# A change to a kernel

A Trainium2 kernel in raw Bass. Each change is traced through the code before it is run; then its result is given, and at the end why.

## The inputs

From the reference program:

~~~python
kernel_name = 'mk_adj_resnorm_d2_adj_r2_625ab3'
~~~

The reference program's inputs, by name, type and shape:

~~~text
x: float32 [8, 1024, 256]
adj: float32 [8, 1024, 1024]
L0_gnn_W1: float32 [512, 256]
L0_gnn_b1: float32 [512]
L0_gnn_gamma: float32 [512]
L0_gnn_beta: float32 [512]
L0_gnn_W2: float32 [256, 512]
L0_gnn_b2: float32 [256]
L1_gnn_W: float32 [256, 512]
~~~

## The kernel

This version passes the check below. Parts that the changes do not touch are left out, as marked.

~~~python
from contextlib import ExitStack
import concourse.bass as bass
from concourse import mybir
F32 = mybir.dt.float32
F32R = mybir.dt.float32r
BF16 = mybir.dt.bfloat16
ALU = mybir.AluOpType
ACT = mybir.ActivationFunctionType
P = 128
NORM_EPS = 1e-5
DEG_EPS = 1e-6
TINY = 1.1754944e-38
PRODUCT_BANKS = {
    "S1": (0, 1, 2, 3, 4, 5, 0, 1),
    "S2": (2, 3, 4, 5),
    "P": (0, 1, 2, 0, 1, 2, 0, 1),
    "Q": (3, 4, 5, 3, 4, 5, 3, 4),
    "S3": (0, 1, 2, 5, 3, 4, 0, 1),
    "S4": (2, 5, 3, 4, 0, 1, 2, 5),
    "V": (3, 4, 0, 1, 3, 4, 0, 1),
    "L": (2, 5, 3, 4, 0, 1, 4, 5),
}
TRANSPOSE_BANKS = (6, 7)
N_BANKS = 8
GROUP = 2
SECOND_CHUNK = {0: (0, 1, 2), 1: (3, 4), 2: (5, 6), 3: (7,)}
LAG_T = 3
LAG_Q = 4
H_SLOTS = 4
DN_LAG = 3
def graph_net(nc, x, adj, W1, b1, gamma, beta, W2, b2, WL, out):
    B, C, D = x.shape
    DH = W1.shape[0]
    NT = C // P
    ND = D // P
    NH = DH // P
    CH = 512
    NCH = C // CH
    assert NCH == 2 and NT == 8 and ND == 2 and NH == 4
    Q = 32
    NB = P // Q
    RB = C // NB
    assert RB == Q * NT
    DP = D + 2
    YP = 2 * D + 1
    W_FILLS = 3
    W2_TURN, W1_TURN, WL_TURN = 0, 2, 4
    BW2_BANK = 5
    def adj_turn(c):
        return c + min(c + 1, W_FILLS)
    setup_fills = [0, 0, 0, 0, 0, 1, W_FILLS + NT, W_FILLS + NT]
    setup_empties = [1, 1, 1, 1, 1, 1, W_FILLS + NT, W_FILLS + NT]
    IN_0, IN_B = 16, 16 * NB
    OUT_0, OUT_B = 16 * (NT // 2), 16 * NB * (NT // 2)
    bank_of, nth = {}, {}
# ... lines 56 to 88 left out
    with ctx:
        at = [(nc.sbuf_base + 63) // 64 * 64]
        def place(name, shape, dt, offset=None):
            n = 4 if dt != BF16 else 2
            for d in shape[1:]:
                n *= d
            if offset is None:
                offset = at[0]
                at[0] += (n + 63) // 64 * 64
            return nc.alloc_sbuf_tensor_at(name, shape, dt, offset=offset), offset, offset + (n + 63) // 64 * 64
        raw, raw_at, _ = place("raw", [P, NT, C], F32)
        H, _, _ = place("H", [P, NT, C], F32R)
        adjT, _, _ = place("adjT", [P, NT, C], F32)
        HT, HT_at, _ = place("HT", [P, NT, C], F32R)
        x_hi, _, _ = place("x_hi", [P, NT, DP], F32R)
        x_lo, _, _ = place("x_lo", [P, NT, D], F32R)
        m_hi, m_hi_at, _ = place("m_hi", [P, NT, D], F32R)
        m_lo, _, _ = place("m_lo", [P, NT, D], F32R)
        x_in, _, _ = place("x_in", [P, NT, D], F32)
        xres, _, _ = place("xres", [P, NT, D], F32)
        w_row, _, _ = place("w_row", [P, C], F32)
        W1T, _, _ = place("W1T", [P, ND, DH], F32)
        gW2T, _, _ = place("gW2T", [P, NH, D], F32)
        WLT, _, _ = place("WLT", [P, ND, 2 * D], F32)
        b1_row, _, _ = place("b1_row", [P, DH], F32)
        b2_row, _, _ = place("b2_row", [P, D], F32)
        bW2_row, _, _ = place("bW2_row", [P, D], F32)
        x1T, _, _ = place("x1T", [P, 2, ND, P], F32)
        q_f32, q_at, _ = place("q_f32", [P, 2, D], F32)
        o_f32, _, _ = place("o_f32", [P, 2, D], F32)
        ident, _, _ = place("ident", [P, P], F32)
        small, _, _ = place("small", [P, 20, NT], F32)
        zT, _, nxt = place("zT", [P, ND, C], F32, raw_at)
        hrow, _, nxt = place("hrow", [P, H_SLOTS, DH], F32, nxt)
        xnT, _, _ = place("xnT", [P, 2, NH, P], F32, nxt)
        adjB, _, _ = place("adjB", [P, NT, NB, RB], F32, raw_at)
        yv, _, _ = place("yv", [P, NT, YP], F32, HT_at)
        unread, _, _ = place("unread", [P, C], F32, q_at)
        W1n, _, nxt = place("W1n", [P, NH, D], F32, m_hi_at)
        W2n, _, nxt = place("W2n", [P, ND, DH], F32, nxt)
        WLn, _, nxt = place("WLn", [P, ND, 2 * D], F32, nxt)
        W2T, _, _ = place("W2T", [P, NH, D], F32, nxt)
        beta_wide, _, _ = place("beta_wide", [P, NH, P], F32, HT_at)
        def col(n):
            return small[:, n, :]
        (dn, dn_pos, dn_safe, dn_inv, rDn, be_safe, rBe, deg_safe, rdeg, std_h, rstd_h, std_1, rstd_1,
         std_o, rstd_o, gb) = (col(n) for n in range(16))
        gamma_c, beta_c, eps_c = gb[:, 0:NH], gb[:, NH:2 * NH], small[:, 16, 0:1]
        stats, _, _ = place("stats", [P, 3, NT, 6], F32)
        mv, _, _ = place("mv", [P, 3, NT, 2], F32)
        assert NT >= 2 * NH and at[0] <= nc.sbuf_usable_end, (at[0], nc.sbuf_usable_end)
        banks = [ctx.enter_context(nc.psum_tensor(f"bank{n}", [P, 512], F32)) for n in range(N_BANKS)]
        def sem(name):
            return ctx.enter_context(nc.semaphore(name))
        bank_full = [sem(f"bank_full{n}") for n in range(N_BANKS)]
        bank_empty = [sem(f"bank_empty{n}") for n in range(N_BANKS)]
# ... lines 145 to 147 left out
        x_loaded, w_loaded, W2_loaded, W1_loaded, WL_loaded, rows_loaded, bias_loaded, table_loaded = (
            sem(n) for n in ("x_loaded", "w_loaded", "W2_loaded", "W1_loaded", "WL_loaded",
                              "rows_loaded", "bias_loaded",
                              "table_loaded"))
# ... lines 152 to 157 left out
        be_done, rBe_ready, m_hi_done = (sem(n) for n in ("be_done", "rBe_ready", "m_hi_done"))
        relu_done = sem("relu_done")
        deg_done, rdeg_done, o_done, sum_done = (sem(n) for n in ("deg_done", "rdeg_done", "o_done", "sum_done"))
        norms = ("h", "1", "o")
        stats_done = sem("stats_done")
        var_done = {n: sem(f"var_done_{n}") for n in norms}
        std_done = {n: sem(f"std_done_{n}") for n in norms}
        rstd_done = {n: sem(f"rstd_done_{n}") for n in norms}
        normed = {n: sem(f"normed_{n}") for n in norms}
        W2T_scaled, beta_wide_done = sem("W2T_scaled"), sem("beta_wide_done")
        out_stored = sem("out_stored")
        def bank(stage, tile):
            return banks[bank_of[stage, tile]]
        def full(stage, tile, b):
            n = bank_of[stage, tile]
            return bank_full[n], b * fills[n] + (setup_fills[n] + nth[stage, tile] + 1)
        def emptied(stage, tile, b):
            n = bank_of[stage, tile]
            return bank_empty[n], b * fills[n] + (setup_empties[n] + nth[stage, tile] + 1)
        def free(stage, tile, b):
            n = bank_of[stage, tile]
            return bank_empty[n], b * fills[n] + (setup_empties[n] + nth[stage, tile])
        def fills_bank(ins, stage, tile):
            ins.then_inc(bank_full[bank_of[stage, tile]], 1)
        def empties_bank(ins, stage, tile):
            ins.then_inc(bank_empty[bank_of[stage, tile]], 1)
        def over_graphs(eng, graph):
            with eng.Fori(0, B - 1) as b:
                graph(b, True)
            graph(B - 1, False)
        block = ctx.enter_context(nc.Block())
        @block.sync
        def _(sp):
# ... lines 191 to 196 left out
            def load_first_rows(j):
                sp.dma_start(raw[:, 2 * j:2 * j + 2, :],
                             adj[0, 2 * j * P:(2 * j + 2) * P, :].rearrange("(t p) e -> p t e", p=P))\
                  .then_inc(raw_loaded[j], 16)
# ... lines 201 to 205 left out
            def load_x(b):
                for a in range(NB):
                    sp.dma_start(x_in[a * Q:(a + 1) * Q, :, :],
                                 x[b, a * RB:(a + 1) * RB, :].rearrange("(t r) d -> r t d", r=Q)).then_inc(x_loaded, 16)
            def load_w(b):
                sp.dma_start(w_row[:, :], adj[b, 0, :].partition_broadcast(P)).then_inc(w_loaded, 16)
            sp.dma_start(W2n[:, :, :], W2.rearrange("(t p) d -> p t d", p=P)).then_inc(W2_loaded, 16)
            sp.dma_start(x_in[:, :, :], x[0, :, :].rearrange("(t p) d -> p t d", p=P)).then_inc(x_loaded, 16)
            load_first_rows(0)
            sp.dma_start(W1n[:, :, :], W1.rearrange("(t p) d -> p t d", p=P)).then_inc(W1_loaded, 16)
            sp.dma_start(WLn[:, :, :], WL.rearrange("(t p) d -> p t d", p=P)).then_inc(WL_loaded, 16)
            load_first_rows(1)
            load_first_rows(2)
            load_w(0)
            load_first_rows(3)
            sp.dma_start(b1_row[:, :], b1.partition_broadcast(P)).then_inc(bias_loaded, 16)
            sp.dma_start(b2_row[:, :], b2.partition_broadcast(P)).then_inc(bias_loaded, 16)
            def graph(b, more, first):
                if more:
                    sp.wait_ge(dn_ready, b * NT + NT)
                    load_w(b + 1)
                    sp.wait_ge(xb_ready, b * NT + NT)
                    sp.wait_ge(x_split, b * NT + NT)
                    load_x(b + 1)
                    sp.wait_ge(*full("Q", NT - 1, b))
                    load_graph(b + 1)
                    for t in range(NT):
                        sp.wait_ge(H_ready, (b + 1) * NT + t + 1)
                        sp.wait_ge(dn_ready, (b + 1) * NT + t + 1)
                        load_adjB(b + 1, t)
                for j in range(NT // 2):
                    sp.wait_ge(normed["o"], b * NT + 2 * j + 2)
                    if first:
                        sp.dma_start(out[b, 2 * j * P:(2 * j + 2) * P, :].rearrange("(t p) d -> p t d", p=P),
                                     xres[:, 2 * j:2 * j + 2, :]).then_inc(out_stored, 16)
                    else:
                        for a in range(NB):
                            sp.dma_start(out[b, a * RB + 2 * j * Q:a * RB + (2 * j + 2) * Q, :]
                                         .rearrange("(t r) d -> r t d", r=Q),
                                         xres[a * Q:(a + 1) * Q, 2 * j:2 * j + 2, :]).then_inc(out_stored, 16)
# ... lines 246 to 273 left out
            def graph(b, more):
                for i in range(NT):
                    pool.wait_ge(q_hi_done, b * NT + i + 1)
                    nc.gpsimd.tensor_tensor(x_lo[:, i, :], q_f32[:, i % 2, :], x_hi[:, i, 0:D].bitcast(F32),
                                            ALU.subtract).then_inc(q_split, 1)
                if more:
                    split_x(b + 1)
                    pool.wait_ge(out_stored, b * OUT_B + OUT_0)
                    residual(b + 1)
            over_graphs(pool, graph)
        @block.scalar
        def _(act):
            act.dma_start(beta_c, beta.rearrange("(k p) -> p k", p=P), allow_slow_non_contiguous=True)\
               .then_inc(rows_loaded, 16)
            act.dma_start(gamma_c, gamma.rearrange("(k p) -> p k", p=P), allow_slow_non_contiguous=True)\
               .then_inc(rows_loaded, 16)
            act.wait_ge(eps_ready, 1)
            nc.scalar.activation(small[:, 17, 0:1], eps_c, ACT.Sqrt).then_inc(table_loaded, 1)
            def split_x_hi(b):
                act.wait_ge(x_loaded, b * IN_B + IN_0)
                nc.scalar.activation(x_hi[:, :, 0:D], x_in[:, :, :], ACT.Copy).then_inc(x_hi_done, 1)
            def split_first_x_hi():
                act.wait_ge(x_loaded, IN_0)
                nc.scalar.activation(x_hi[:, 0:NT // 2, 0:D], x_in[:, 0:NT // 2, :], ACT.Copy).then_inc(x_hi_half, 1)
                nc.scalar.activation(x_hi[:, NT // 2:NT, 0:D], x_in[:, NT // 2:NT, :], ACT.Copy)\
                  .then_inc(x_hi_done, 1)
            def take_weights(turn, targets):
                for tb, target in zip(TRANSPOSE_BANKS, targets):
                    act.wait_ge(bank_full[tb], turn + 1)
                    nc.scalar.activation(target, banks[tb][:, :], ACT.Copy).then_inc(bank_empty[tb], 1)
            take_weights(W2_TURN, [W2T[:, 2 * k:2 * k + 2, :].rearrange("p k o -> p (k o)") for k in range(NH // 2)])
            split_first_x_hi()
            def take_m_hi(stage, e, b, n):
                act.wait_ge(*full(stage, e, b))
                act.wait_ge(rBe_ready, b * NT + (e + 1 if stage == "S1" else NT))
                nc.scalar.activation(m_hi[:, e, :], bank(stage, e)[:, 0:D], ACT.Identity, scale=rBe[:, e:e + 1])\
                  .then_inc(m_hi_done, 1)
            def root(norm, which, std, i, b):
                act.wait_ge(var_done[norm], b * NT + i + 1)
                nc.scalar.activation(std[:, i:i + 1], mv[:, which, i, 1:2], ACT.Sqrt, bias=eps_c)\
                  .then_inc(std_done[norm], 1)
            def take_adjT(c):
                for half in range(2):
                    tb = TRANSPOSE_BANKS[half]
                    act.wait_ge(bank_full[tb], adj_turn(c) + 1)
                    nc.scalar.activation(adjT[:, half * 4:half * 4 + 4, c * P:(c + 1) * P],
                                         banks[tb][:, :].rearrange("p (k c) -> p k c", c=P), ACT.Copy)\
                      .then_inc(bank_empty[tb], 1)
            for c in range(NT - 1):
                take_adjT(c)
                if c == 0:
                    take_weights(W1_TURN, [W1T[:, d, :] for d in range(ND)])
                if c == 1:
                    take_weights(WL_TURN, [WLT[:, d, :] for d in range(ND)])
            take_m_hi("S1", 0, 0, 0)
            take_m_hi("S1", 1, 0, 1)
            take_adjT(NT - 1)
            for e in range(2, NT):
                take_m_hi("S1", e, 0, e)
            def graph(b, more):
                def take_zT(ch):
                    for d in range(ND):
                        act.wait_ge(*full("S2", ch * ND + d, b))
                        act.wait_ge(HT_ready, b * NT + NT)
                        act.wait_ge(dn_ready, b * NT + NT)
                        empties_bank(nc.scalar.activation(zT[:, d, ch * CH:(ch + 1) * CH],
                                                          bank("S2", ch * ND + d)[:, :], ACT.Copy), "S2", ch * ND + d)
                take_zT(0)
                for s in range(NT + LAG_Q):
                    if s < NT:
                        act.wait_ge(*emptied("P", s, b))
                        nc.scalar.activation(hrow[:, s % H_SLOTS, :], hrow[:, s % H_SLOTS, :], ACT.Relu)\
                          .then_inc(relu_done, 1)
                    if s == max(SECOND_CHUNK) - 1:
                        take_zT(1)
                    if 0 <= s - LAG_T < NT:
                        i = s - LAG_T
                        act.wait_ge(*full("TH", i, b))
                        empties_bank(nc.scalar.activation(xnT[:, i % 2, :, :].rearrange("p k c -> p (k c)"),
                                                          bank("TH", i)[:, :], ACT.Copy), "TH", i)
                    if s < NT:
                        root("h", 0, std_h, s, b)
                    if s >= LAG_Q:
                        i = s - LAG_Q
                        act.wait_ge(*emptied("Q", i, b))
                        nc.scalar.activation(x_hi[:, i, 0:D], q_f32[:, i % 2, :], ACT.Copy).then_inc(q_hi_done, 1)
                for e in range(NT):
                    take_m_hi("S3", e, b, NT + e)
                if more:
                    split_x_hi(b + 1)
                def take_x1T(i):
                    act.wait_ge(*full("TX", i, b))
                    empties_bank(nc.scalar.activation(x1T[:, i % 2, :, :].rearrange("p k c -> p (k c)"),
                                                      bank("TX", i)[:, 0:D], ACT.Copy), "TX", i)
                for i in range(NT - 2):
                    root("1", 1, std_1, i, b)
                take_x1T(0)
                take_x1T(1)
                root("1", 1, std_1, NT - 2, b)
                root("1", 1, std_1, NT - 1, b)
                for i in range(NT):
                    act.wait_ge(*full("V", i, b))
                    empties_bank(nc.scalar.activation(yv[:, i, 0:2 * D], bank("V", i)[:, :], ACT.Copy), "V", i)
                    if i + 2 < NT:
                        take_x1T(i + 2)
                for i in range(NT):
                    root("o", 2, std_o, i, b)
                if more:
                    for e in range(NT):
                        take_m_hi("S1", e, b + 1, e)
            over_graphs(act, graph)
        @block.vector
        def _(dve):
            def build_first_H(c):
                dve.wait_ge(raw_loaded[c // 2], IN_0)
                nc.vector.tensor_scalar(H[:, c, :], raw[:, c, :], 0.0, None, ALU.not_equal).then_inc(H_ready, 1)
# ... lines 390 to 394 left out
            def sum_Dn(c, b):
                dve.wait_ge(raw_loaded[c // 2], b * IN_B + IN_0)
                if c == 0:
                    dve.wait_ge(w_loaded, b * 16 + 16)
                else:
                    dve.wait_ge(dn_ready, b * NT + c)
                nc.vector.scalar_tensor_tensor(out=unread[:, :], in0=raw[:, c, :], scalar=0.0, in1=w_row[:, :],
                                               op0=ALU.not_equal, op1=ALU.mult,
                                               accum_out=dn[:, c:c + 1]).then_inc(dn_ready, 1)
            def build_rDn(b):
                dve.wait_ge(dn_ready, b * NT + NT)
                nc.vector.tensor_scalar(dn_pos, dn, 0.0, None, ALU.is_gt).then_inc(rDn_part, 1)
                nc.vector.tensor_scalar(dn_safe, dn, TINY, None, ALU.max).then_inc(rDn_part, 1)
                dve.wait_ge(rDn_part, b * 3 + 2)
                nc.vector.reciprocal(dn_inv, dn_safe).then_inc(rDn_part, 1)
                dve.wait_ge(rDn_part, b * 3 + 3)
                nc.vector.tensor_tensor(rDn, dn_inv, dn_pos, ALU.mult).then_inc(rDn_ready, 1)
            def inverse_root(norm, std, rstd, i, b):
                dve.wait_ge(std_done[norm], b * NT + i + 1)
                nc.vector.reciprocal(rstd[:, i:i + 1], std[:, i:i + 1]).then_inc(rstd_done[norm], 1)
            def centre(norm, which, rows, rstd, i, b):
                dve.wait_ge(rstd_done[norm], b * NT + i + 1)
                nc.vector.tensor_scalar(rows, rows, mv[:, which, i, 0:1], rstd[:, i:i + 1],
                                        ALU.subtract, ALU.mult).then_inc(normed[norm], 1)
            def moments(norm, which, src, i, b):
                nc.vector.bn_stats(stats[:, which, i, :], src)
                dve.drain()
                nc.vector.bn_aggr(mv[:, which, i, :], stats[:, which, i, :]).then_inc(var_done[norm], 1)
            def take_m_lo(stage, e, b, n):
                dve.wait_ge(m_hi_done, b * (2 * NT) + (n + 1))
                empties_bank(nc.vector.scalar_tensor_tensor(
                    out=m_lo[:, e, :], in0=bank(stage, e)[:, 0:D], scalar=rBe[:, e:e + 1],
                    in1=m_hi[:, e, :].bitcast(F32), op0=ALU.mult, op1=ALU.subtract), stage, e)
            def build_HT_columns(c):
                for tb in TRANSPOSE_BANKS:
                    dve.wait_ge(bank_empty[tb], adj_turn(c) + 1)
                nc.vector.tensor_scalar(HT[:, :, c * P:(c + 1) * P], adjT[:, :, c * P:(c + 1) * P], 0.0, None,
                                        ALU.not_equal).then_inc(HT_ready, 1)
# ... lines 433 to 436 left out
            def build_HT_rows(k, b):
                dve.wait_ge(adjT_ready, (b - 1) * NT + NT)
                nc.vector.tensor_scalar(HT[:, k, :], adjT[:, k, :], 0.0, None, ALU.not_equal).then_inc(HT_ready, 1)
            for n in range(BW2_BANK):
                nc.vector.memset(banks[n][:, 0:1], 0.0).then_inc(bank_empty[n], 1)
            dve.wait_ge(rows_loaded, 16 * 2)
            for k in range(NH):
                nc.vector.tensor_copy(beta_wide[:, k, :], beta_c[:, k:k + 1].to_broadcast([P, P]))\
                  .then_inc(beta_wide_done, 1)
            def scale_W2T():
                for n in range(NH // 2):
                    dve.wait_ge(bank_empty[TRANSPOSE_BANKS[n]], W2_TURN + 1)
                    for k in (2 * n, 2 * n + 1):
                        nc.vector.tensor_scalar(gW2T[:, k, :], W2T[:, k, :], gamma_c[:, k:k + 1], None, ALU.mult)\
                          .then_inc(W2T_scaled, 1)
            def take_rBe(e, b):
                dve.wait_ge(*full("S1", e, b))
                nc.vector.tensor_scalar(be_safe[:, e:e + 1], bank("S1", e)[:, D:D + 1], 1.0, None, ALU.max)\
                  .then_inc(be_done, 1)
                dve.wait_ge(be_done, b * NT + e + 1)
                nc.vector.reciprocal(rBe[:, e:e + 1], be_safe[:, e:e + 1]).then_inc(rBe_ready, 1)
            def split_first_x_lo(tiles):
                for t in tiles:
                    nc.vector.tensor_tensor(x_lo[:, t, :], x_in[:, t, :], x_hi[:, t, 0:D].bitcast(F32), ALU.subtract)\
                      .then_inc(x_split, 1)
            dve.wait_ge(x_hi_half, 1)
            split_first_x_lo(range(NT // 2))
            build_first_H(0)
            dve.wait_ge(x_hi_done, 1)
            split_first_x_lo(range(NT // 2, NT))
            dve.wait_ge(bank_full[BW2_BANK], 1)
            nc.vector.tensor_copy(bW2_row[:, :], banks[BW2_BANK][:, 0:D]).then_inc(bank_empty[BW2_BANK], 1)
            build_first_H(1)
            scale_W2T()
            for c in range(2, NT):
                build_first_H(c)
                build_HT_columns(c - 2)
                if c >= NT // 2:
                    sum_Dn(c - NT // 2, 0)
            build_HT_columns(NT - 2)
            n_side = TRANSPOSE_BANKS[0]
            take_rBe(0, 0)
            dve.wait_ge(bank_full[TRANSPOSE_BANKS[1]], adj_turn(NT - 1) + 1)
            for e in range(NT):
                if e == 2:
# ... lines 482 to 484 left out
                take_m_lo("S1", e, 0, e)
                if n_side <= e + 1 < NT:
                    take_rBe(e + 1, 0)
            for c in range(NT // 2, NT):
                sum_Dn(c, 0)
            build_rDn(0)
            def graph(b, more):
                dve.wait_ge(bias_loaded, 16 * 2)
                dve.wait_ge(rDn_ready, b + 1)
                for s in range(NT + LAG_Q):
# ... lines 495 to 498 left out
                            in1=b1_row[:, :], op0=ALU.mult, op1=ALU.add), "P", s)
                    if 0 <= s - 1 < NT:
                        inverse_root("h", std_h, rstd_h, s - 1, b)
                        centre("h", 0, hrow[:, (s - 1) % H_SLOTS, :], rstd_h, s - 1, b)
                    if s < NT:
                        dve.wait_ge(relu_done, b * NT + s + 1)
                        moments("h", 0, hrow[:, s % H_SLOTS, :], s, b)
                    if s >= LAG_Q:
                        i = s - LAG_Q
                        dve.wait_ge(*full("Q", i, b))
                        if i >= 2:
                            dve.wait_ge(q_split, b * NT + i - 1)
                        empties_bank(nc.vector.tensor_tensor(q_f32[:, i % 2, :], bank("Q", i)[:, 0:D],
                                                             bW2_row[:, :], ALU.add), "Q", i)
                if more:
                    dve.wait_ge(q_split, b * NT + NT)
                for e in range(NT):
# ... lines 516 to 519 left out
                for i in range(NT + 1):
                    if i < NT:
                        dve.wait_ge(*full("S4", i, b))
                        empties_bank(nc.vector.scalar_tensor_tensor(
                            out=xres[:, i, :], in0=bank("S4", i)[:, 0:D], scalar=rDn[:, i:i + 1],
                            in1=xres[:, i, :], op0=ALU.mult, op1=ALU.add), "S4", i)
                    if i > 0:
                        inverse_root("1", std_1, rstd_1, i - 1, b)
                    if i < NT:
                        dve.wait_ge(*emptied("S4", i, b))
                        nc.vector.bn_stats(stats[:, 1, i, :], xres[:, i, :]).then_inc(stats_done, 1)
                    if i > 0:
                        if i < NT:
                            dve.wait_ge(stats_done, b * NT + i + 1)
                        centre("1", 1, xres[:, i - 1, :], rstd_1, i - 1, b)
                    if i < NT:
                        if i == 0:
                            dve.drain()
                        nc.vector.bn_aggr(mv[:, 1, i, :], stats[:, 1, i, :]).then_inc(var_done["1"], 1)
                nc.vector.memset(yv[:, :, 2 * D:YP], 1.0).then_inc(y_ones, 1)
                if more:
                    for c in range(NT):
                        build_H_tile(c, b + 1)
# ... lines 543 to 545 left out
                for i in range(NT + 1):
# ... lines 547 to 557 left out
                    if i < NT:
                        dve.wait_ge(rdeg_done, b * NT + i + 1)
                        empties_bank(nc.vector.scalar_tensor_tensor(
                            out=o_f32[:, i % 2, :], in0=bank("L", i)[:, 0:D], scalar=rdeg[:, i:i + 1],
                            in1=yv[:, i, 0:D], op0=ALU.mult, op1=ALU.add), "L", i)
                        dve.wait_ge(*emptied("L", i, b))
                        nc.vector.scalar_tensor_tensor(out=xres[:, i, :], in0=o_f32[:, i % 2, :], scalar=0.0,
                                                       in1=xres[:, i, :], op0=ALU.max, op1=ALU.add)\
                          .then_inc(sum_done, 1)
                        dve.wait_ge(sum_done, b * NT + i + 1)
# ... lines 568 to 580 left out
        def _(pe):
            mm = nc.tensor.matmul
            pe.wait_ge(ident_ready, 1)
            def transpose_weights(turn, fours):
                for tb, four in zip(TRANSPOSE_BANKS, fours):
                    if turn > 0:
                        pe.wait_ge(bank_empty[tb], turn)
                    for j, src in enumerate(four):
                        last = nc.tensor.transpose(banks[tb][:, j * P:(j + 1) * P], src, ident[:, :])
                    last.then_inc(bank_full[tb], 1)
            pe.wait_ge(W2_loaded, 16)
            transpose_weights(W2_TURN, [[W2n[:, o, k * P:(k + 1) * P] for k in (2 * n, 2 * n + 1) for o in range(ND)]
                                        for n in range(NH // 2)])
            pe.wait_ge(beta_wide_done, NH)
            for tb in TRANSPOSE_BANKS:
                pe.wait_ge(bank_empty[tb], W2_TURN + 1)
            for k in range(NH):
                last = mm(banks[BW2_BANK][:, 0:D], beta_wide[:, k, :], W2T[:, k, :],
                          start=(k == 0), stop=(k == NH - 1))
            last.then_inc(bank_full[BW2_BANK], 1)
            pe.wait_ge(ones_ready, 1)
            def tiled(stage, b, n_cols, ready, parts, operands, before_last=None):
                def one(i, k):
                    for part in range(parts):
                        lhsT, rhs = operands(k, i, part)
                        last = mm(bank(stage, i)[:, 0:n_cols], lhsT, rhs, start=(k == 0 and part == 0),
                                  stop=(k == NT - 1 and part == parts - 1))
                    if k == NT - 1:
                        fills_bank(last, stage, i)
                for k in range(NT):
                    ready(k)
                    for i in range(GROUP):
                        if k == 0:
                            pe.wait_ge(*free(stage, i, b))
                        one(i, k)
                for i in range(GROUP, NT):
                    if i == NT - 1 and before_last:
                        before_last()
                    pe.wait_ge(*free(stage, i, b))
                    for k in range(NT):
                        one(i, k)
            def H_columns(c, e):
                return H[:, c, e * P:(e + 1) * P]
            def s1_step(e, c, b):
                lhsT = H_columns(c, e)
                hi = (bank("S1", e)[:, 0:DP], lhsT, x_hi[:, c, :])
                lo = (bank("S1", e)[:, 0:D], lhsT, x_lo[:, c, :])
                for n, args in enumerate((hi, lo) if c < NT - 1 else (lo, hi)):
                    last = mm(*args, start=(c == 0 and n == 0), stop=(c == NT - 1 and n == 1))
                if c == NT - 1:
                    fills_bank(last, "S1", e)
            def transpose_adj(c):
                for half, tb in enumerate(TRANSPOSE_BANKS):
                    pe.wait_ge(bank_empty[tb], adj_turn(c))
                    for k in range(4):
                        kt = half * 4 + k
                        last = nc.tensor.transpose(banks[tb][:, k * P:(k + 1) * P],
                                                   raw[:, c, kt * P:(kt + 1) * P], ident[:, :])
                    last.then_inc(bank_full[tb], 1)
            n_side = TRANSPOSE_BANKS[0]
            for c in range(NT):
                pe.wait_ge(H_ready, c + 1)
                pe.wait_ge(x_split, c + 1)
                for e in range(n_side):
                    if c == 0:
                        pe.wait_ge(*free("S1", e, 0))
                    s1_step(e, c, 0)
                transpose_adj(c)
                if c == 0:
                    pe.wait_ge(W1_loaded, 16)
                    transpose_weights(W1_TURN, [[W1n[:, h, d * P:(d + 1) * P] for h in range(NH)] for d in range(ND)])
                if c == 1:
                    pe.wait_ge(WL_loaded, 16)
                    transpose_weights(WL_TURN, [[WLn[:, o, (side * ND + d) * P:(side * ND + d + 1) * P]
                                                 for side in range(2) for o in range(ND)] for d in range(ND)])
            for e in range(n_side, NT):
                pe.wait_ge(*free("S1", e, 0))
                for c in range(NT):
                    s1_step(e, c, 0)
            pe.wait_ge(W2T_scaled, NH)
            def graph(b, more):
                def s2_step(ch, k):
                    for d in range(ND):
                        job = ch * ND + d
                        if k == 0:
                            pe.wait_ge(*free("S2", job, b))
                        for n, m in enumerate((m_hi, m_lo)):
                            last = mm(bank("S2", job)[:, :], m[:, k, d * P:(d + 1) * P],
                                      HT[:, k, ch * CH:(ch + 1) * CH], start=(k == 0 and n == 0),
                                      stop=(k == NT - 1 and n == 1))
                        if k == NT - 1:
                            fills_bank(last, "S2", job)
# ... lines 673 to 677 left out
                for s in range(NT + LAG_Q):
# ... lines 679 to 689 left out
                    i = s - LAG_T
                    if 0 <= i < NT:
                        pe.wait_ge(*free("TH", i, b))
                        pe.wait_ge(normed["h"], b * NT + i + 1)
                        for k in range(NH):
                            last = nc.tensor.transpose(bank("TH", i)[:, k * P:(k + 1) * P],
                                                       hrow[:, i % H_SLOTS, k * P:(k + 1) * P], ident[:, :])
# ... lines 697 to 704 left out
                        fills_bank(last, "Q", i)
                def transpose_x1(i):
                    pe.wait_ge(*free("TX", i, b))
                    pe.wait_ge(normed["1"], b * NT + i + 1)
                    for d in range(ND):
                        last = nc.tensor.transpose(bank("TX", i)[:, d * P:(d + 1) * P],
                                                   xres[:, i, d * P:(d + 1) * P], ident[:, :])
                    fills_bank(last, "TX", i)
                tiled("S3", b, D, lambda c: pe.wait_ge(q_split, b * NT + c + 1), 2,
                      lambda c, e, part: (H_columns(c, e), (x_hi, x_lo)[part][:, c, 0:D]))
                tiled("S4", b, D, lambda e: pe.wait_ge(*emptied("S3", e, b)), 2,
                      lambda e, i, part: (HT[:, e, i * P:(i + 1) * P], (m_hi, m_lo)[part][:, e, :]),
                      before_last=lambda: (transpose_x1(0), transpose_x1(1)))
# ... lines 718 to 738 left out
_INS = ['x', 'adj', 'L0_gnn_W1', 'L0_gnn_b1', 'L0_gnn_gamma', 'L0_gnn_beta', 'L0_gnn_W2', 'L0_gnn_b2', 'L1_gnn_W']
def kernel(**inputs):
# ... lines 741 to 746 left out
    for name in _INS:
        a = _np.ascontiguousarray(inputs[name])
        arrays[f"in_{name}_dram"] = a
        args.append(nc.dram_tensor(f"in_{name}_dram", a.shape, _mybir.dt.from_np(a.dtype), kind="ExternalInput").ap())
    shape = inputs['x'].shape
    args.append(nc.dram_tensor("out_0_dram", shape, _mybir.dt.from_np(_np.dtype('float32')),
# ... lines 753 to 757 left out
~~~

## The check

Each version is built for the chip and then run in the instruction-level simulator with its race detector on. The run must end, and the outputs must be finite and agree with the reference within bounds. A version can fail by a data race, a semaphore race, a deadlock, NaN or inf, wrong values, a read of memory that it has not written, or a refusal by the build. The simulator fills memory that was never written with NaN and refuses most reads of bytes that still belong to an earlier tile.

## Change 1, to the kernel above

~~~diff
--- before.py
+++ after.py
@@ -24,8 +24,8 @@
 N_BANKS = 8
 GROUP = 2
 SECOND_CHUNK = {0: (0, 1, 2), 1: (3, 4), 2: (5, 6), 3: (7,)}
-LAG_T = 3
-LAG_Q = 4
+LAG_T = 1
+LAG_Q = 2
 H_SLOTS = 4
 DN_LAG = 3
 def graph_net(nc, x, adj, W1, b1, gamma, beta, W2, b2, WL, out):
@@ -43,13 +43,11 @@
     assert RB == Q * NT
     DP = D + 2
     YP = 2 * D + 1
-    W_FILLS = 3
-    W2_TURN, W1_TURN, WL_TURN = 0, 2, 4
-    BW2_BANK = 5
+    W1_TURN, WL_TURN, W2_TURN, BW2_TURN = 0, 1, 2 + NT, 3 + NT
     def adj_turn(c):
-        return c + min(c + 1, W_FILLS)
-    setup_fills = [0, 0, 0, 0, 0, 1, W_FILLS + NT, W_FILLS + NT]
-    setup_empties = [1, 1, 1, 1, 1, 1, W_FILLS + NT, W_FILLS + NT]
+        return 2 + c
+    setup_fills = [0, 0, 0, 0, 0, 0, 4 + NT, 3 + NT]
+    setup_empties = [1, 1, 1, 1, 1, 1, 4 + NT, 3 + NT]
     IN_0, IN_B = 16, 16 * NB
     OUT_0, OUT_B = 16 * (NT // 2), 16 * NB * (NT // 2)
     bank_of, nth = {}, {}
@@ -105,7 +103,7 @@
         m_hi, m_hi_at, _ = place("m_hi", [P, NT, D], F32R)
         m_lo, _, _ = place("m_lo", [P, NT, D], F32R)
         x_in, _, _ = place("x_in", [P, NT, D], F32)
-        xres, _, _ = place("xres", [P, NT, D], F32)
+        xres, xres_at, _ = place("xres", [P, NT, D], F32)
         w_row, _, _ = place("w_row", [P, C], F32)
         W1T, _, _ = place("W1T", [P, ND, DH], F32)
         gW2T, _, _ = place("gW2T", [P, NH, D], F32)
@@ -127,16 +125,18 @@
         W1n, _, nxt = place("W1n", [P, NH, D], F32, m_hi_at)
         W2n, _, nxt = place("W2n", [P, ND, DH], F32, nxt)
         WLn, _, nxt = place("WLn", [P, ND, 2 * D], F32, nxt)
-        W2T, _, _ = place("W2T", [P, NH, D], F32, nxt)
-        beta_wide, _, _ = place("beta_wide", [P, NH, P], F32, HT_at)
+        gamma_row, _, nxt = place("gamma_row", [P, DH], F32, xres_at)
+        beta_row, _, nxt = place("beta_row", [P, DH], F32, nxt)
+        W2b, _, nxt = place("W2b", [P, DH], F32, nxt)
+        bW2_wide, _, _ = place("bW2_wide", [P, ND, P], F32, nxt)
         def col(n):
             return small[:, n, :]
         (dn, dn_pos, dn_safe, dn_inv, rDn, be_safe, rBe, deg_safe, rdeg, std_h, rstd_h, std_1, rstd_1,
-         std_o, rstd_o, gb) = (col(n) for n in range(16))
-        gamma_c, beta_c, eps_c = gb[:, 0:NH], gb[:, NH:2 * NH], small[:, 16, 0:1]
+         std_o, rstd_o, neg_mean_1) = (col(n) for n in range(16))
+        eps_c, bW2_c = small[:, 16, 0:1], small[:, 18, 0:ND]
         stats, _, _ = place("stats", [P, 3, NT, 6], F32)
         mv, _, _ = place("mv", [P, 3, NT, 2], F32)
-        assert NT >= 2 * NH and at[0] <= nc.sbuf_usable_end, (at[0], nc.sbuf_usable_end)
+        assert at[0] <= nc.sbuf_usable_end, (at[0], nc.sbuf_usable_end)
         banks = [ctx.enter_context(nc.psum_tensor(f"bank{n}", [P, 512], F32)) for n in range(N_BANKS)]
         def sem(name):
             return ctx.enter_context(nc.semaphore(name))
@@ -159,12 +159,14 @@
         relu_done = sem("relu_done")
         deg_done, rdeg_done, o_done, sum_done = (sem(n) for n in ("deg_done", "rdeg_done", "o_done", "sum_done"))
         norms = ("h", "1", "o")
+        neg_mean_done = sem("neg_mean_done")
         stats_done = sem("stats_done")
         var_done = {n: sem(f"var_done_{n}") for n in norms}
         std_done = {n: sem(f"std_done_{n}") for n in norms}
         rstd_done = {n: sem(f"rstd_done_{n}") for n in norms}
-        normed = {n: sem(f"normed_{n}") for n in norms}
-        W2T_scaled, beta_wide_done = sem("W2T_scaled"), sem("beta_wide_done")
+        normed = {n: sem(f"normed_{n}") for n in ("1", "o")}
+        W2_part, W2_centred, WL_centred, bW2_wide_done = (
+            sem(n) for n in ("W2_part", "W2_centred", "WL_centred", "bW2_wide_done"))
         out_stored = sem("out_stored")
         def bank(stage, tile):
             return banks[bank_of[stage, tile]]
@@ -209,15 +211,17 @@
                                  x[b, a * RB:(a + 1) * RB, :].rearrange("(t r) d -> r t d", r=Q)).then_inc(x_loaded, 16)
             def load_w(b):
                 sp.dma_start(w_row[:, :], adj[b, 0, :].partition_broadcast(P)).then_inc(w_loaded, 16)
-            sp.dma_start(W2n[:, :, :], W2.rearrange("(t p) d -> p t d", p=P)).then_inc(W2_loaded, 16)
+            sp.dma_start(W1n[:, :, :], W1.rearrange("(t p) d -> p t d", p=P)).then_inc(W1_loaded, 16)
+            sp.dma_start(WLn[:, :, :], WL.rearrange("(t p) d -> p t d", p=P)).then_inc(WL_loaded, 16)
             sp.dma_start(x_in[:, :, :], x[0, :, :].rearrange("(t p) d -> p t d", p=P)).then_inc(x_loaded, 16)
             load_first_rows(0)
-            sp.dma_start(W1n[:, :, :], W1.rearrange("(t p) d -> p t d", p=P)).then_inc(W1_loaded, 16)
-            sp.dma_start(WLn[:, :, :], WL.rearrange("(t p) d -> p t d", p=P)).then_inc(WL_loaded, 16)
             load_first_rows(1)
+            sp.dma_start(W2n[:, :, :], W2.rearrange("(t p) d -> p t d", p=P)).then_inc(W2_loaded, 16)
             load_first_rows(2)
+            load_first_rows(3)
+            sp.dma_start(beta_row[:, :], beta.partition_broadcast(P)).then_inc(rows_loaded, 16)
+            sp.dma_start(gamma_row[:, :], gamma.partition_broadcast(P)).then_inc(rows_loaded, 16)
             load_w(0)
-            load_first_rows(3)
             sp.dma_start(b1_row[:, :], b1.partition_broadcast(P)).then_inc(bias_loaded, 16)
             sp.dma_start(b2_row[:, :], b2.partition_broadcast(P)).then_inc(bias_loaded, 16)
             def graph(b, more, first):
@@ -283,10 +287,6 @@
             over_graphs(pool, graph)
         @block.scalar
         def _(act):
-            act.dma_start(beta_c, beta.rearrange("(k p) -> p k", p=P), allow_slow_non_contiguous=True)\
-               .then_inc(rows_loaded, 16)
-            act.dma_start(gamma_c, gamma.rearrange("(k p) -> p k", p=P), allow_slow_non_contiguous=True)\
-               .then_inc(rows_loaded, 16)
             act.wait_ge(eps_ready, 1)
             nc.scalar.activation(small[:, 17, 0:1], eps_c, ACT.Sqrt).then_inc(table_loaded, 1)
             def split_x_hi(b):
@@ -301,8 +301,9 @@
                 for tb, target in zip(TRANSPOSE_BANKS, targets):
                     act.wait_ge(bank_full[tb], turn + 1)
                     nc.scalar.activation(target, banks[tb][:, :], ACT.Copy).then_inc(bank_empty[tb], 1)
-            take_weights(W2_TURN, [W2T[:, 2 * k:2 * k + 2, :].rearrange("p k o -> p (k o)") for k in range(NH // 2)])
+            take_weights(W1_TURN, [W1T[:, d, :] for d in range(ND)])
             split_first_x_hi()
+            take_weights(WL_TURN, [WLT[:, d, :] for d in range(ND)])
             def take_m_hi(stage, e, b, n):
                 act.wait_ge(*full(stage, e, b))
                 act.wait_ge(rBe_ready, b * NT + (e + 1 if stage == "S1" else NT))
@@ -321,14 +322,16 @@
                       .then_inc(bank_empty[tb], 1)
             for c in range(NT - 1):
                 take_adjT(c)
-                if c == 0:
-                    take_weights(W1_TURN, [W1T[:, d, :] for d in range(ND)])
-                if c == 1:
-                    take_weights(WL_TURN, [WLT[:, d, :] for d in range(ND)])
             take_m_hi("S1", 0, 0, 0)
             take_m_hi("S1", 1, 0, 1)
             take_adjT(NT - 1)
-            for e in range(2, NT):
+            for e in range(2, TRANSPOSE_BANKS[0]):
+                take_m_hi("S1", e, 0, e)
+            take_weights(W2_TURN, [gW2T[:, 2 * k:2 * k + 2, :].rearrange("p k o -> p (k o)") for k in range(NH // 2)])
+            act.wait_ge(bank_full[TRANSPOSE_BANKS[0]], BW2_TURN + 1)
+            nc.scalar.activation(bW2_row[:, :], banks[TRANSPOSE_BANKS[0]][:, 0:D], ACT.Copy)\
+              .then_inc(bank_empty[TRANSPOSE_BANKS[0]], 1)
+            for e in range(TRANSPOSE_BANKS[0], NT):
                 take_m_hi("S1", e, 0, e)
             def graph(b, more):
                 def take_zT(ch):
@@ -373,9 +376,15 @@
                 root("1", 1, std_1, NT - 1, b)
                 for i in range(NT):
                     act.wait_ge(*full("V", i, b))
-                    empties_bank(nc.scalar.activation(yv[:, i, 0:2 * D], bank("V", i)[:, :], ACT.Copy), "V", i)
+                    act.wait_ge(rstd_done["1"], b * NT + i + 1)
+                    empties_bank(nc.scalar.activation(yv[:, i, 0:2 * D], bank("V", i)[:, :], ACT.Identity,
+                                                      scale=rstd_1[:, i:i + 1]), "V", i)
                     if i + 2 < NT:
                         take_x1T(i + 2)
+                act.wait_ge(neg_mean_done, b + 1)
+                for i in range(NT):
+                    nc.scalar.activation(xres[:, i, :], xres[:, i, :], ACT.Identity, scale=rstd_1[:, i:i + 1],
+                                         bias=neg_mean_1[:, i:i + 1]).then_inc(normed["1"], 1)
                 for i in range(NT):
                     root("o", 2, std_o, i, b)
                 if more:
@@ -437,18 +446,35 @@
             def build_HT_rows(k, b):
                 dve.wait_ge(adjT_ready, (b - 1) * NT + NT)
                 nc.vector.tensor_scalar(HT[:, k, :], adjT[:, k, :], 0.0, None, ALU.not_equal).then_inc(HT_ready, 1)
-            for n in range(BW2_BANK):
+            for n in range(TRANSPOSE_BANKS[0]):
                 nc.vector.memset(banks[n][:, 0:1], 0.0).then_inc(bank_empty[n], 1)
-            dve.wait_ge(rows_loaded, 16 * 2)
-            for k in range(NH):
-                nc.vector.tensor_copy(beta_wide[:, k, :], beta_c[:, k:k + 1].to_broadcast([P, P]))\
-                  .then_inc(beta_wide_done, 1)
-            def scale_W2T():
-                for n in range(NH // 2):
-                    dve.wait_ge(bank_empty[TRANSPOSE_BANKS[n]], W2_TURN + 1)
-                    for k in (2 * n, 2 * n + 1):
-                        nc.vector.tensor_scalar(gW2T[:, k, :], W2T[:, k, :], gamma_c[:, k:k + 1], None, ALU.mult)\
-                          .then_inc(W2T_scaled, 1)
+            def centre_weights(parts, done):
+                for n, part in enumerate(parts):
+                    nc.vector.bn_stats(stats[:, 0, n, :], part)
+                dve.drain()
+                for n, part in enumerate(parts):
+                    nc.vector.bn_aggr(mv[:, 0, n, :], stats[:, 0, n, :])
+                dve.drain()
+                for n, part in enumerate(parts):
+                    nc.vector.tensor_scalar(part, part, mv[:, 0, n, 0:1], None, ALU.subtract).then_inc(done, 1)
+            dve.wait_ge(WL_loaded, 16)
+            centre_weights([WLn[:, o, side * D:(side + 1) * D] for o in range(ND) for side in range(2)], WL_centred)
+            def prepare_W2():
+                dve.wait_ge(W2_loaded, 16)
+                dve.wait_ge(rows_loaded, 16 * 2)
+                for o in range(ND):
+                    if o > 0:
+                        dve.wait_ge(W2_part, o)
+                    nc.vector.scalar_tensor_tensor(out=W2b[:, :], in0=W2n[:, o, :], scalar=1.0, in1=beta_row[:, :],
+                                                   op0=ALU.mult, op1=ALU.mult, accum_out=bW2_c[:, o:o + 1])\
+                      .then_inc(W2_part, 1)
+                dve.wait_ge(W2_part, ND)
+                for o in range(ND):
+                    nc.vector.tensor_tensor(W2n[:, o, :], W2n[:, o, :], gamma_row[:, :], ALU.mult).then_inc(W2_part, 1)
+                    nc.vector.tensor_copy(bW2_wide[:, o, :], bW2_c[:, o:o + 1].to_broadcast([P, P]))\
+                      .then_inc(bW2_wide_done, 1)
+                dve.wait_ge(W2_part, 2 * ND)
+                centre_weights([W2n[:, o, :] for o in range(ND)], W2_centred)
             def take_rBe(e, b):
                 dve.wait_ge(*full("S1", e, b))
                 nc.vector.tensor_scalar(be_safe[:, e:e + 1], bank("S1", e)[:, D:D + 1], 1.0, None, ALU.max)\
@@ -464,15 +490,12 @@
             build_first_H(0)
             dve.wait_ge(x_hi_done, 1)
             split_first_x_lo(range(NT // 2, NT))
-            dve.wait_ge(bank_full[BW2_BANK], 1)
-            nc.vector.tensor_copy(bW2_row[:, :], banks[BW2_BANK][:, 0:D]).then_inc(bank_empty[BW2_BANK], 1)
             build_first_H(1)
-            scale_W2T()
             for c in range(2, NT):
                 build_first_H(c)
                 build_HT_columns(c - 2)
-                if c >= NT // 2:
-                    sum_Dn(c - NT // 2, 0)
+                if c == NT - 2:
+                    prepare_W2()
             build_HT_columns(NT - 2)
             n_side = TRANSPOSE_BANKS[0]
             take_rBe(0, 0)
@@ -485,7 +508,7 @@
                 take_m_lo("S1", e, 0, e)
                 if n_side <= e + 1 < NT:
                     take_rBe(e + 1, 0)
-            for c in range(NT // 2, NT):
+            for c in range(NT):
                 sum_Dn(c, 0)
             build_rDn(0)
             def graph(b, more):
@@ -499,7 +522,6 @@
                             in1=b1_row[:, :], op0=ALU.mult, op1=ALU.add), "P", s)
                     if 0 <= s - 1 < NT:
                         inverse_root("h", std_h, rstd_h, s - 1, b)
-                        centre("h", 0, hrow[:, (s - 1) % H_SLOTS, :], rstd_h, s - 1, b)
                     if s < NT:
                         dve.wait_ge(relu_done, b * NT + s + 1)
                         moments("h", 0, hrow[:, s % H_SLOTS, :], s, b)
@@ -508,8 +530,10 @@
                         dve.wait_ge(*full("Q", i, b))
                         if i >= 2:
                             dve.wait_ge(q_split, b * NT + i - 1)
-                        empties_bank(nc.vector.tensor_tensor(q_f32[:, i % 2, :], bank("Q", i)[:, 0:D],
-                                                             bW2_row[:, :], ALU.add), "Q", i)
+                        dve.wait_ge(rstd_done["h"], b * NT + i + 1)
+                        empties_bank(nc.vector.scalar_tensor_tensor(
+                            out=q_f32[:, i % 2, :], in0=bank("Q", i)[:, 0:D], scalar=rstd_h[:, i:i + 1],
+                            in1=bW2_row[:, :], op0=ALU.mult, op1=ALU.add), "Q", i)
                 if more:
                     dve.wait_ge(q_split, b * NT + NT)
                 for e in range(NT):
@@ -523,19 +547,21 @@
                         empties_bank(nc.vector.scalar_tensor_tensor(
                             out=xres[:, i, :], in0=bank("S4", i)[:, 0:D], scalar=rDn[:, i:i + 1],
                             in1=xres[:, i, :], op0=ALU.mult, op1=ALU.add), "S4", i)
-                    if i > 0:
-                        inverse_root("1", std_1, rstd_1, i - 1, b)
                     if i < NT:
                         dve.wait_ge(*emptied("S4", i, b))
                         nc.vector.bn_stats(stats[:, 1, i, :], xres[:, i, :]).then_inc(stats_done, 1)
                     if i > 0:
                         if i < NT:
                             dve.wait_ge(stats_done, b * NT + i + 1)
-                        centre("1", 1, xres[:, i - 1, :], rstd_1, i - 1, b)
+                        inverse_root("1", std_1, rstd_1, i - 1, b)
                     if i < NT:
                         if i == 0:
                             dve.drain()
                         nc.vector.bn_aggr(mv[:, 1, i, :], stats[:, 1, i, :]).then_inc(var_done["1"], 1)
+                dve.wait_ge(var_done["1"], b * NT + NT)
+                dve.wait_ge(rstd_done["1"], b * NT + NT)
+                nc.vector.scalar_tensor_tensor(out=neg_mean_1, in0=mv[:, 1, :, 0], scalar=-1.0, in1=rstd_1,
+                                               op0=ALU.mult, op1=ALU.mult).then_inc(neg_mean_done, 1)
                 nc.vector.memset(yv[:, :, 2 * D:YP], 1.0).then_inc(y_ones, 1)
                 if more:
                     for c in range(NT):
@@ -561,6 +587,7 @@
                             out=o_f32[:, i % 2, :], in0=bank("L", i)[:, 0:D], scalar=rdeg[:, i:i + 1],
                             in1=yv[:, i, 0:D], op0=ALU.mult, op1=ALU.add), "L", i)
                         dve.wait_ge(*emptied("L", i, b))
+                        dve.wait_ge(normed["1"], b * NT + i + 1)
                         nc.vector.scalar_tensor_tensor(out=xres[:, i, :], in0=o_f32[:, i % 2, :], scalar=0.0,
                                                        in1=xres[:, i, :], op0=ALU.max, op1=ALU.add)\
                           .then_inc(sum_done, 1)
@@ -588,16 +615,11 @@
                     for j, src in enumerate(four):
                         last = nc.tensor.transpose(banks[tb][:, j * P:(j + 1) * P], src, ident[:, :])
                     last.then_inc(bank_full[tb], 1)
-            pe.wait_ge(W2_loaded, 16)
-            transpose_weights(W2_TURN, [[W2n[:, o, k * P:(k + 1) * P] for k in (2 * n, 2 * n + 1) for o in range(ND)]
-                                        for n in range(NH // 2)])
-            pe.wait_ge(beta_wide_done, NH)
-            for tb in TRANSPOSE_BANKS:
-                pe.wait_ge(bank_empty[tb], W2_TURN + 1)
-            for k in range(NH):
-                last = mm(banks[BW2_BANK][:, 0:D], beta_wide[:, k, :], W2T[:, k, :],
-                          start=(k == 0), stop=(k == NH - 1))
-            last.then_inc(bank_full[BW2_BANK], 1)
+            pe.wait_ge(W1_loaded, 16)
+            transpose_weights(W1_TURN, [[W1n[:, h, d * P:(d + 1) * P] for h in range(NH)] for d in range(ND)])
+            pe.wait_ge(WL_centred, 2 * ND)
+            transpose_weights(WL_TURN, [[WLn[:, o, (side * ND + d) * P:(side * ND + d + 1) * P]
+                                         for side in range(2) for o in range(ND)] for d in range(ND)])
             pe.wait_ge(ones_ready, 1)
             def tiled(stage, b, n_cols, ready, parts, operands, before_last=None):
                 def one(i, k):
@@ -646,18 +668,19 @@
                         pe.wait_ge(*free("S1", e, 0))
                     s1_step(e, c, 0)
                 transpose_adj(c)
-                if c == 0:
-                    pe.wait_ge(W1_loaded, 16)
-                    transpose_weights(W1_TURN, [[W1n[:, h, d * P:(d + 1) * P] for h in range(NH)] for d in range(ND)])
-                if c == 1:
-                    pe.wait_ge(WL_loaded, 16)
-                    transpose_weights(WL_TURN, [[WLn[:, o, (side * ND + d) * P:(side * ND + d + 1) * P]
-                                                 for side in range(2) for o in range(ND)] for d in range(ND)])
+            pe.wait_ge(W2_centred, ND)
+            transpose_weights(W2_TURN, [[W2n[:, o, k * P:(k + 1) * P] for k in (2 * n, 2 * n + 1) for o in range(ND)]
+                                        for n in range(NH // 2)])
+            pe.wait_ge(bank_empty[TRANSPOSE_BANKS[0]], BW2_TURN)
+            pe.wait_ge(bW2_wide_done, ND)
+            for o in range(ND):
+                last = mm(banks[TRANSPOSE_BANKS[0]][:, o * P:(o + 1) * P], bW2_wide[:, o, :], ident[:, :],
+                          start=True, stop=True)
+            last.then_inc(bank_full[TRANSPOSE_BANKS[0]], 1)
             for e in range(n_side, NT):
                 pe.wait_ge(*free("S1", e, 0))
                 for c in range(NT):
                     s1_step(e, c, 0)
-            pe.wait_ge(W2T_scaled, NH)
             def graph(b, more):
                 def s2_step(ch, k):
                     for d in range(ND):
@@ -690,7 +713,7 @@
                     i = s - LAG_T
                     if 0 <= i < NT:
                         pe.wait_ge(*free("TH", i, b))
-                        pe.wait_ge(normed["h"], b * NT + i + 1)
+                        pe.wait_ge(relu_done, b * NT + i + 1)
                         for k in range(NH):
                             last = nc.tensor.transpose(bank("TH", i)[:, k * P:(k + 1) * P],
                                                        hrow[:, i % H_SLOTS, k * P:(k + 1) * P], ident[:, :])
@@ -705,7 +728,7 @@
                         fills_bank(last, "Q", i)
                 def transpose_x1(i):
                     pe.wait_ge(*free("TX", i, b))
-                    pe.wait_ge(normed["1"], b * NT + i + 1)
+                    pe.wait_ge(*emptied("S4", i, b))
                     for d in range(ND):
                         last = nc.tensor.transpose(bank("TX", i)[:, d * P:(d + 1) * P],
                                                    xres[:, i, d * P:(d + 1) * P], ident[:, :])
~~~

### Trace

1. Hunks in order.
 - LAG_T 3→1 and LAG_Q 4→2.
 - Turns renumbered: W1 0, WL 1, adj 2+c, W2 10, BW2 11. setup_fills and setup_empties change for banks 5, 6, 7.
 - `xres_at` is kept. W2T and beta_wide go. gamma_row, beta_row, W2b, bW2_wide are laid over xres. neg_mean_1 and bW2_c take parts of `small`.
 - Semaphores: neg_mean_done, W2_part, W2_centred, WL_centred, bW2_wide_done are new. normed["h"], W2T_scaled, beta_wide_done go.
 - SP: load order changes; beta and gamma arrive as rows.
 - ACT: W1 and WL taken first; W2 and BW2 taken between m_hi(5) and m_hi(6). V is scaled by rstd_1, and xres is normed on ACT.
 - DVE: six bank memsets, centre_weights, prepare_W2 at c = 6, all sum_Dn late, no centring of hrow, Q scaled by rstd_h, neg_mean_1 formed.
 - PE: W1 and WL transposes first, W2 transposes and BW2 after the S1 main loop. TH waits relu_done; TX waits emptied S4.

2. Bank counts. Bank 6 is filled by W1, WL, eight adj tiles, W2 and BW2: 12 = 4+NT. Bank 7 has all but BW2: 11 = 3+NT. Each fill has one ACT take. PE waits for `turn` empties: W1 none, WL 1, adj(0) 2, adj(7) 9, W2 10, BW2 11. ACT waits turn+1. Banks 0 to 5 get one memset empty each, matching setup_empties of 1. The counts agree.

3. Does setup deadlock? PE needs WL_centred 4; DVE centres right after its memsets and WL_loaded, before waiting on x_hi_half. ACT takes W1 before the x split and WL after it, so nothing circles. DVE's prepare_W2 waits only for DMAs whose SP issue has no wait before it. W2 on PE needs bank_empty 10, which ACT's take_adjT(7) gives. ACT's W2 take comes after m_hi(5), whose inputs come from S1 tiles 0 to 5, already filled. S1(6) sits in bank 0 and needs m_lo(0) only. No cycle appears.

4. The lags. ACT at s=2 issues Relu(2) and then take_zT(1), which needs S2 jobs 2 and 3; SECOND_CHUNK ends them at PE step 3. Before that PE has TH(1), which needs relu_done 2, and Q(0), which needs xnT(0), copied by ACT at s=1. Q(1) goes to bank 4, held by S2 job 2, at step 3; its free wait needs take_zT(1), reached without Q(1). The order inside PE's step (lines 679 to 689) is left out. The hrow slot rewritten at step s was read by TH(s-4); by s-1 DVE has waited for full Q(s-3), later than that TH on PE, where matmuls complete in order. For xnT[i%2], TH(i) follows Q(i-2) on PE, so the copy is ordered.

5. prepare_W2. W2_part goes 1, 2, then 4, and the waits are 1, 2 and 4. The accumulator column is read after the wait for 2, W2n is scaled after that, and statistics follow the wait for 4. centre_weights drains between bn_stats, bn_aggr and the subtract. The Trainium skill's Vector engine page warns that a pipeline flush between ops does not make a same-engine read safe, but an explicit drain stands here. The mathematics holds: centring each gamma-scaled row of W2 removes the mean term, and `bW2_wide.T @ ident` puts bW2[o*128+n] in column n on every partition. The two starts in bank 6 use disjoint columns and each is a complete group.

6. The xres overlay holds 2048+2048+2048+1024 = 7168 of 8192 bytes. Does Pool's first residual write land on it while gamma_row is in use? The first residual call and its waits are left out, so this stays open and carries no verdict.

7. The W2n bytes. Which tensor shares them, now that W2 is used late? W1n is [P,4,256] F32 at m_hi_at: 4096 bytes. W2n follows at m_hi_at+4096, [P,2,512], 4096 bytes. m_hi is [P,8,256], 1024 bytes per tile, 8192 in all. So m_hi(0..3) lies over W1n and m_hi(4..7) over W2n: m_hi(4) is W2n[:,0,0:256], m_hi(5) is W2n[:,0,256:512].

8. Readers of W2n: PE, after the c loop, runs `pe.wait_ge(W2_centred, ND)` and transposes `W2n[:, o, k*P:(k+1)*P]` for both o and all k, into bank 6 (k 0,1) and bank 7 (k 2,3). That includes both ranges above.
 Writers: ACT runs `for e in range(2, TRANSPOSE_BANKS[0]): take_m_hi("S1", e, 0, e)`, which is e = 2, 3, 4, 5, and only then take_weights(W2_TURN, ...), the first ACT wait on bank_full 11.
 Tiles 6 and 7 come after that wait and are ordered.

9. Can another wait order m_hi(4) behind the transposes? take_m_hi(4) waits full("S1",4): bank 4's fill from the c = 7 matmul, issued on PE before transpose_adj(7) and so before W2's transposes. It also waits rBe_ready ≥ 5, from DVE. take_rBe(4) itself waits full S1(4) again. DVE's printed wait ahead of its loop is `dve.wait_ge(bank_full[TRANSPOSE_BANKS[1]], adj_turn(NT - 1) + 1)`, now 10: that is adj(7), one fill short of W2's 11. The three lines at e == 2 are left out; the printed build_HT_columns uses bank_empty at adj_turn(c)+1, at most 10. ACT's take_adjT(7) also waits for 10. No printed wait on ACT or its producers sees a W2 transpose complete before m_hi(4) or m_hi(5).

10. Is it ordered the other way, as a read that surely ended? PE's W2 transposes begin once bank_empty reaches 10, after take_adjT(7); ACT goes straight on to m_hi(2) to m_hi(5). The engines are independent and synchronise only through semaphores, as the Trainium skill's architecture page states. In time PE may well finish first, yet nothing ties the ACT write to the PE read. The old order moved W2 first: its transposes preceded all S1 matmuls on PE, so the S1 fill covered them. Moving them behind the main loop lost that cover.

11. The remaining places. The DVE centring of W2n precedes W2_centred, but ACT's m_hi(4) still follows it: DVE reaches take_rBe after prepare_W2. WLn lies under m_lo(0..3); its transposes precede S1 on PE, so full S1 covers them. ACT's norm of xres waits neg_mean_done, and its V waits cover the TX reads: V(i) follows TX(i) on PE. DVE's later xres update waits normed["1"].

12. Weighing: the unordered PE read of W2n against the ACT writes of m_hi(4) and m_hi(5) follows from printed lines and holds on every schedule as a missing order. The xres overlay is only open. Wrong values would need ACT to overtake PE, which is less likely than the detector reporting the pair. The forecast is a data race in SBUF during setup.

Verdict before the run: it fails with a data race (chance of passing: 12 in 100).

### Result

The version failed with a data race.

~~~text
RaceCondition: Single-core race (core 0)
WRITE(m_hi_55) without proper synchronization with prior op READ(W2n_78) which is PE instruction #177, but this WRITE is only synchronized with PE instructions through #176.
Prior Instruction I-2664 :  PE Matmult wait:S[bank_empty6]>=10 out=[dt.float32@bank6_set:[[512, 128], [1, 128]]] in=[dt.float32@ident_69_set:[[128, 128], [1, 128]], dt.float32@W2n_78_set:[[1024, 128], [1, 128]]] start_tensor_calc=True stop_tensor_calc=True is_transpose=True tile_size=(128, 128) tile_position=(0, 0) 
Current Instruction I-808 : ACT Activation wait:S[rBe_ready]>=5 out=[dt.float32r@m_hi_55_set+1024:[[2048, 128], [1, 256]]] in=[dt.float32@bank4_set:[[512, 128], [1, 256]], 0, dt.float32@small_70_set+52:[[160, 128], [1, 1]], 0] func=ActivationFunctionType.Identity  update:S[m_hi_done]++1
~~~

## Trying a fix

Steps 7 to 10 found this fault. `m_hi_55_set+1024` is tile 4 at 256 elements a tile, I-808; PE instruction #177 is I-2664, the `W2n_78` transpose waiting for `bank_empty6` at 10. A repair must put ACT's W2 take before m_hi(4).

~~~diff
--- before.py
+++ after.py
@@ -326,7 +326,7 @@
             take_m_hi("S1", 1, 0, 1)
             take_adjT(NT - 1)
+            take_weights(W2_TURN, [gW2T[:, 2 * k:2 * k + 2, :].rearrange("p k o -> p (k o)") for k in range(NH // 2)])
             for e in range(2, TRANSPOSE_BANKS[0]):
                 take_m_hi("S1", e, 0, e)
-            take_weights(W2_TURN, [gW2T[:, 2 * k:2 * k + 2, :].rearrange("p k o -> p (k o)") for k in range(NH // 2)])
             act.wait_ge(bank_full[TRANSPOSE_BANKS[0]], BW2_TURN + 1)
             nc.scalar.activation(bW2_row[:, :], banks[TRANSPOSE_BANKS[0]][:, 0:D], ACT.Copy)\
~~~

ACT now waits for `bank_full` 11 on banks 6 and 7, so every W2n transpose has completed before m_hi(4) and m_hi(5). No count or space changes. PE's W2 transposes need only `W2_centred` and ten empties, both given earlier, so no cycle appears. The main risk is the xres overlay: Pool's first residual is left out, and its write may be unordered against the last reads of `bW2_wide` or the gamma and beta rows. Chance of passing: 64 in 100.

The patched version passed the check.

The run confirms the build, the values and a silent race detector; the patched version was not run on a chip. The patch cures the fault but adds more order than needed: `m_hi(2)` and `m_hi(3)` lie over `W1n`, yet also wait for the W2 transposes. "A repair must put ACT's W2 take before m_hi(4)" is too strong: ACT waits for `bank_full` 11 on both banks would do.

## Why change 1 failed

A write by another engine to shared bytes needs a semaphore wait that covers the read. The message says that the write is without proper synchronization with the read, and the Trainium skill's architecture page says engines synchronise only through semaphores, so a chip could overwrite W2 before its transpose (not run).

In the earlier passing kernel the W2 transposes preceded all S1 matmuls on PE, so the S1 fill that `take_m_hi` waits for covered them.

The trace in hindsight. The forecast before change 1 was right. Steps 7 to 10 decided it: the byte overlay, the ACT order, and the S1 fill issued before the transposes.

Step 1 is false: "setup_fills and setup_empties change for banks 5, 6, 7". Bank 7 keeps 11 in both lists (3+8 each way) and bank 5's `setup_empties` stays 1; only bank 5's `setup_fills` (1 to 0) and bank 6's pair (11 to 12) change. Step 2 counts 12 and 11 rightly.

Step 3 says that `prepare_W2` "waits only for DMAs". It also waits on `W2_part`, which DVE itself raises, as step 5 counts; no cycle comes of it.

Step 4 rested on left-out PE lines. Step 6's doubt about the first residual write over `xres` stands in the same lines of the patched version, where the simulator reported nothing.

To carry over. When a transpose of an overlaid weight buffer is moved later on PE, check each later write to a buffer that shares its bytes for a semaphore wait, direct or through another engine, on that transpose or on a PE matmul or transpose issued after it; a wait on an earlier PE fill no longer covers it.
